# Transformer layer: multi-head attention, capacity-limited routed experts and a shared expert

A Trainium2 kernel in raw Bass, and a series of changes to it. Each change is traced through the code, then its result is given.

Four functions run in turn, each opening its own `nc.Block()` with one instruction stream per engine, and explicit semaphores order the engines. `prologue` normalises the tokens, builds the projection weights and the router's slots, and stages Q and K as three bf16 parts. `attention` walks eight groups of four heads through three rotating stack buffers: SP loads them, PE forms scores and weighted sums in PSUM, ScalarE applies the exponential, VectorE finds the row maxima, and GpSimd scatters tokens to expert slots. `experts` runs 32 experts in eight turns of four, reusing `q_mem` and `k_mem`, while VectorE divides one group of `attT` per turn by its softmax denominators. `shared` adds the attention projection, the shared expert and the gathered expert rows to the residual and stores it.

## The inputs

The reference program's inputs, by name, type and shape:

~~~text
L0_attn_hidden_states: float32 [2, 1024, 256]
L0_attn_basis_q: float32 [64, 256]
L0_attn_phase_q: float32 [256, 64]
L0_attn_amp_q: float32 [256, 64]
L0_attn_basis_k: float32 [64, 256]
L0_attn_phase_k: float32 [256, 64]
L0_attn_amp_k: float32 [256, 64]
L0_attn_basis_v: float32 [64, 256]
L0_attn_phase_v: float32 [256, 64]
L0_attn_amp_v: float32 [256, 64]
L0_attn_basis_o: float32 [64, 256]
L0_attn_phase_o: float32 [256, 64]
L0_attn_amp_o: float32 [256, 64]
L0_ffn_w_norm: float32 [256]
L0_ffn_w_router: float32 [256, 32]
L0_ffn_w_gate: float32 [32, 256, 176]
L0_ffn_w_up: float32 [32, 256, 176]
L0_ffn_w_down: float32 [32, 176, 256]
L0_ffn_sw_gate: float32 [256, 704]
L0_ffn_sw_up: float32 [256, 704]
L0_ffn_sw_down: float32 [704, 256]
L0_ffn_w_shared_gate: float32 [256, 1]
~~~

## The kernel

This version passes the check below. Parts that the changes do not touch are left out, as marked.

~~~python
from contextlib import ExitStack
import concourse.bass as bass
from concourse import mybir
FP32 = mybir.dt.float32
BF16 = mybir.dt.bfloat16
U32 = mybir.dt.uint32
ALU = mybir.AluOpType
ACT = mybir.ActivationFunctionType
AX = mybir.AxisListType
P = 128
BATCH, SEQ, HID = 2, 1024, 256
TOK = BATCH * SEQ
TILES = TOK // P
HC = HID // P
HEADS, HD, HARM = 16, 16, 64
GH = 4
HG = HEADS // GH
GROUPS = BATCH * HG
KT = SEQ // P
N = 512
QH = SEQ // N
STEPS = QH * KT
EXPERTS, TOPK, FF, CAP = 32, 4, 176, 128
SLOTS = EXPERTS * CAP
FS = 704
FCH = [118] * 5 + [114]
FOFF = [118 * i for i in range(6)]
FHALF = FF // 2
BLK = TOK // N
TPB = N // P
LN_EPS, RMS_EPS = 1e-5, 1e-6
SCALE = HD ** -0.5
TWO_PI_HI, TWO_PI_LO = 6.28125, 0.0019353071795864769
INV_TWO_PI = 0.15915494309189535
ROUND = 1.5 * 2.0 ** 23
PI = 3.1415925
PAIRS = [(0, 0), (0, 1), (0, 2), (1, 0), (1, 1), (2, 0)]
SROWS = HD * len(PAIRS)
KROWS = SROWS + 2
STACK_DMAS = 2 * len(PAIRS) + 1
BIAS_DMAS = 4
UNITS = GH * KT
MBANK = UNITS + 2
def build(nc, x, bq, pq, aq, bk, pk, ak, bv, pv, av, bo, po, ao, w_norm, w_router, w_gate, w_up,
          w_down, sw_gate, sw_up, sw_down, w_sg, out):
    ctx = ExitStack()
    with ctx:
        def sb(name, shape, dt=FP32):
            return ctx.enter_context(nc.sbuf_tensor(name, shape, dt))
        def sem(name):
            return ctx.enter_context(nc.semaphore(name))
        q_parts = nc.dram_tensor("q_parts", (GROUPS, 3, HD * GH, SEQ), BF16).ap()
        k_parts = nc.dram_tensor("k_parts", (GROUPS, 3, HD * GH, SEQ), BF16).ap()
        v_wide = nc.dram_tensor("v_wide", (GROUPS, SEQ, GH * 32), FP32).ap()
        slot_x = nc.dram_tensor("slot_x", (SLOTS, HID), FP32).ap()
        slot_y = nc.dram_tensor("slot_y", (SLOTS + 1, HID), FP32).ap()
        res = sb("res", [P, TILES, HID])
        wide = sb("wide", [P, GROUPS * SEQ])
        xn = wide[:, 0:TILES * HID].rearrange("p (t h) -> p t h", t=TILES)
        xnT = wide[:, TILES * HID:2 * TILES * HID].rearrange("p (c t) -> p c t", c=HC)
        attT = wide[:, :].rearrange("p (g t) -> p g t", g=GROUPS)
        xf = sb("xf", [P, TILES, HID])
        xfT = sb("xfT", [P, HC, TOK])
        q_mem = sb("q_mem", [P, 3 * GH * SEQ // 2])
        k_mem = sb("k_mem", [P, 3 * GH * SEQ // 2])
        q_stack = q_mem[:, :].bitcast(BF16).rearrange("p (b j t) -> p b j t", b=3, j=GH)
        k_stack = k_mem[:, :].bitcast(BF16).rearrange("p (b j t) -> p b j t", b=3, j=GH)
        v_stack = sb("v_stack", [P, 3, KT, GH, 32])
        prob = sb("prob", [P, 3, GH, N])
# ... lines 70 to 85 left out
        nm = sb("nm", [P, 2, 2, 2, KT], BF16)
        nmT = sb("nmT", [32, 2, P], BF16)
        slot = sb("slot", [P, TOPK, TILES], U32)
        wsel = sb("wsel", [P, TOPK, TILES])
        sgate = sb("sgate", [P, TILES])
        small = sb("small", [P, 16, TILES])
        bn = sb("bn", [P, TILES, 6])
        mv = sb("mv", [P, TILES, 2])
        top8 = sb("top8", [P, TILES, 8])
        idx8 = sb("idx8", [P, TILES, 8], U32)
        idxf = sb("idxf", [P, TILES, 8])
        wn = sb("wn", [P, HID])
        iota_e = sb("iota_e", [P, EXPERTS])
        mask_b = sb("mask_b", [P, TILES, EXPERTS], BF16)
        eps = sb("eps", [P, 2])
        psum = ctx.enter_context(nc.psum_tensor("psum", [P, 8, N], FP32))
        probf = prob[:, :, :, :].rearrange("p a b c -> p (a b c)")
        zeros = probf[:, 0:2048]
        phase = probf[:, 2048:2560].rearrange("p (c m h) -> p c m h", c=2, m=4)
        amp = probf[:, 2560:3072].rearrange("p (c m h) -> p c m h", c=2, m=4)
        turn = probf[:, 3072:3584].rearrange("p (c m h) -> p c m h", c=2, m=4)
        ang = probf[:, 3584:4096].rearrange("p (c m h) -> p c m h", c=2, m=4)
        wmat = probf[:, 4096:4608].rearrange("p (c m h) -> p c m h", c=2, m=4)
        rem = probf[:, 4608:5632].rearrange("p (b n) -> p b n", b=2)
        bo_pad = probf[:, 5632:6144].rearrange("p (g j d) -> p g j d", g=HG, j=GH)
        basis = k_mem[:, 5120:5632].rearrange("p (s h) -> p s h", s=2)
        parts = q_mem[:, :].bitcast(BF16).rearrange("p (u s t) -> p u s t", u=4, s=3)
        v_stage = k_mem[:, 0:4096].rearrange("p (b t h d) -> p b t h d", b=4, t=2, h=HEADS)
        vsf = v_stack[:, :, :, :, :].rearrange("p a b c d -> p (a b c d)")
        probs = vsf[:, 0:512].rearrange("p (t e) -> p t e", t=TILES)
        onehot = vsf[:, 512:2560].rearrange("p (k t e) -> p k t e", k=TOPK, t=TILES)
        rtmp = vsf[:, 2560:3072].rearrange("p (t e) -> p t e", t=TILES)
        cum = k_mem[:, 4096:5120].rearrange("p (b t e) -> p b t e", b=2, t=TILES)
        pos = k_mem[:, 5632:6144].rearrange("p (t e) -> p t e", t=TILES)
        prologue(nc, sem, locals())
        attention(nc, sem, locals())
        experts(nc, sem, locals())
        shared(nc, sem, locals())
def prologue(nc, sem, v):
    (x, res, xn, xnT, xf, xfT, psum, ident, ident_b, before, ones_b, bT, wq, wk, wv, wo, boT, wr, rt, rvo) = (
        v["x"], v["res"], v["xn"], v["xnT"], v["xf"], v["xfT"], v["psum"], v["ident"], v["ident_b"], v["before"],
        v["ones_b"], v["bT"], v["wq"], v["wk"], v["wv"], v["wo"], v["boT"], v["wr"], v["rt"], v["rvo"])
    (zeros, phase, amp, turn, ang, wmat, rem, bo_pad, basis, parts, v_stage, probs, onehot, rtmp, cum, pos) = (
        v["zeros"], v["phase"], v["amp"], v["turn"], v["ang"], v["wmat"], v["rem"], v["bo_pad"], v["basis"],
        v["parts"], v["v_stage"], v["probs"], v["onehot"], v["rtmp"], v["cum"], v["pos"])
    (bn, mv, small, eps, wn, top8, idx8, idxf, iota_e, mask_b, slot, wsel, sgate, k_stack) = (
        v["bn"], v["mv"], v["small"], v["eps"], v["wn"], v["top8"], v["idx8"], v["idxf"], v["iota_e"],
        v["mask_b"], v["slot"], v["wsel"], v["sgate"], v["k_stack"])
    slot_x, slot_y, v_wide = v["slot_x"], v["slot_y"], v["v_wide"]
    x_in = [sem(f"x_in{i}") for i in range(BLK)]
    holo_in = sem("holo_in")
    vec_in = sem("vec_in")
    late_in = sem("late_in")
    zero_out = sem("zero_out")
    const_ok = sem("const_ok")
    pool_step = sem("pool_step")
    dve_step = sem("dve_step")
    var_ok = sem("var_ok")
    sqrt_ok = sem("sqrt_ok")
    xn_ok = sem("xn_ok")
    ms_ok = sem("ms_ok")
    xf_ok = sem("xf_ok")
    ang_ok = sem("ang_ok")
# ... lines 149 to 172 left out
    HOLO = 2 * len(mats) + 4
    VDMAS = 2
    with nc.Block() as block:
        @block.sync
        def _(sp):
            xr = x.rearrange("b s h -> (b s) h").rearrange("(t p) h -> p t h", p=P)
            for i in range(BLK):
                sp.dma_start(res[:, TPB * i:TPB * (i + 1), :], xr[:, TPB * i:TPB * (i + 1), :]).then_inc(x_in[i], 16)
            sp.wait_ge(const_ok, 5)
            for i in range(4):
                sp.dma_start(slot_x[1024 * i:1024 * (i + 1), :].rearrange("(p r) h -> p (r h)", p=P),
                             zeros).then_inc(zero_out, 16)
            sp.dma_start(slot_y[SLOTS:SLOTS + 1, :], zeros[0:1, 0:HID]).then_inc(zero_out, 16)
            sgu = v["sw_gu"]
            sp.dma_start(sgu[:, :, 0, :], v["sw_gate"].rearrange("(c p) f -> p c f", p=P)).then_inc(late_in, 16)
            sp.dma_start(sgu[:, :, 1, :], v["sw_up"].rearrange("(c p) f -> p c f", p=P)).then_inc(late_in, 16)
            for i, (o, n) in enumerate(zip(FOFF, FCH)):
                sp.dma_start(v["sw_dn"][0:n, i, :], v["sw_down"][o:o + n, :]).then_inc(late_in, 16)
            for b in range(BATCH):
                for u in range(4):
                    dst = (v["q_parts"], v["k_parts"])[u // 2]
                    sp.wait_ge(low_ok, 8 * b + 4 + u + 1)
                    for i in range(2):
                        sp.dma_start(dst[HG * b + 2 * (u % 2) + i, :, :, :].rearrange("s p t -> p s t"),
                                     parts[64 * i:64 * (i + 1), u, :, :]).then_inc(part_out[u], 16)
            for u in range(4):
                sp.wait_ge(part_out[u], 16 * 2 * BATCH)
            sp.wait_ge(zero_out, 16 * 5)
            sp.wait_ge(late_in, 16 * 8)
        @block.gpsimd
        def _(pool):
            pool.memset(ident[:, :], 0.0).then_inc(pool_step, 1)
            pool.memset(ident_b[:, :], 0.0).then_inc(pool_step, 1)
            pool.memset(before[:, :], 1.0).then_inc(pool_step, 1)
            pool.wait_ge(pool_step, 3)
            for m in (ident, ident_b):
                pool.affine_select(out=m[:, :], in_=m[:, :], compare_op=ALU.not_equal, fill=1.0, base=0,
                                   pattern=[[-1, P]], channel_multiplier=1).then_inc(const_ok, 1)
            pool.affine_select(out=before[:, :], in_=before[:, :], compare_op=ALU.is_gt, fill=0.0, base=0,
                               pattern=[[1, P]], channel_multiplier=-1).then_inc(const_ok, 1)
            pool.memset(ones_b[:, :], 1.0).then_inc(const_ok, 1)
            pool.memset(zeros, 0.0).then_inc(const_ok, 1)
            pool.iota(iota_e[:, :], pattern=[[1, EXPERTS]], base=0, channel_multiplier=0,
                      allow_small_or_imprecise_dtypes=True).then_inc(const_ok, 1)
            for b in range(BLK):
                pool.wait_ge(xn_ok, TPB * (b + 1))
                sl = slice(TPB * b, TPB * (b + 1))
                pool.tensor_tensor(res[:, sl, :], res[:, sl, :], xn[:, sl, :], ALU.add).then_inc(pool_step, 1)
        @block.scalar
        def _(act):
# ... lines 223 to 226 left out
            for m, (ph, am) in enumerate(mats):
                act.dma_start(phase[:, :, m, :], ph.rearrange("(c p) h -> p c h", p=P)).then_inc(holo_in, 16)
                act.dma_start(amp[:, :, m, :], am.rearrange("(c p) h -> p c h", p=P)).then_inc(holo_in, 16)
            wn_src = v["w_norm"].rearrange("(a h) -> a h", a=1)
            act.dma_start(wn[:, :], wn_src.broadcast_to([P, HID])).then_inc(vec_in, 16)
            act.dma_start(wr[:, :, 0:EXPERTS], v["w_router"].rearrange("(c p) e -> p c e", p=P)).then_inc(vec_in, 16)
            with nc.allow_non_contiguous_dma(reason="one column of 256 weights"):
                act.dma_start(wr[:, :, EXPERTS:EXPERTS + 1],
                              v["w_sg"].rearrange("(c p) e -> p c e", p=P)).then_inc(vec_in, 16)
            act.wait_ge(ang_ok, 1)
            act.activation(wmat, ang, ACT.Sin).then_inc(sin_ok, 1)
            act.wait_ge(var_ok, 1)
            act.activation(small[:, 0, :], mv[:, :, 1], ACT.Sqrt, bias=eps[:, 0:1]).then_inc(sqrt_ok, 1)
            for t in range(TILES):
                act.wait_ge(xn_ok, t + 1)
                act.activation(xf[:, t, :], xn[:, t, :], ACT.Square, scale=1.0 / 16.0,
                               accum_out=small[:, 4, t:t + 1]).then_inc(ms_ok, 1)
            act.wait_ge(ms_ok, TILES)
            act.activation(small[:, 5, :], small[:, 4, :], ACT.Sqrt, bias=eps[:, 1:2]).then_inc(sqrt_ok, 1)
            for b in range(BLK):
                blk = slice(N * b, N * (b + 1))
                for c in range(HC):
                    act.wait_ge(tr_ok, 4 * b + c + 1)
                    act.copy(xnT[:, c, blk], psum[:, c, :]).then_inc(xnT_ok, 1)
                for i, dst in enumerate((rt[:, b % 2, :], rvo[:, :])):
                    act.wait_ge(r_ok, 2 * b + i + 1)
                    if i == 0 and b >= 2:
                        act.wait_ge(qk_ok, 4 * (b - 1))
                    if i == 1 and b >= 1:
                        act.wait_ge(v_ok, 2 * b)
                    act.copy(dst, psum[:, 4, :] if i == 0 else psum[:, 5, :]).then_inc(rs_ok, 1)
# ... lines 258 to 266 left out
                for i in range(2):
# ... lines 268 to 270 left out
                    if n >= 4:
                        act.wait_ge(v_out[n % 4], VDMAS * 16 * (n // 4))
                    act.copy(v_stage[:, n % 4, :, :, 0:HD],
                             psum[:, 4 + i, :].rearrange("p (t h d) -> p t h d", t=2, h=HEADS)).then_inc(vs_ok, 1)
                    act.wait_ge(vs_ok, n + 1)
# ... lines 276 to 281 left out
            act.activation(probs, probs, ACT.Exp).then_inc(exp_ok, 1)
            act.activation(small[:, 10, :], small[:, 9, :], ACT.Tanh, scale=0.5).then_inc(exp_ok, 1)
            for i in range(4):
                act.wait_ge(v_out[i], VDMAS * 16 * 2)
        @block.tensor
        def _(pe):
# ... lines 288 to 304 left out
            for b in range(BLK):
                blk = slice(N * b, N * (b + 1))
                for src, ok, free, bank in ((xn, xn_ok, xnT_ok, 0), (xf, xf_ok, xfT_ok, 2)):
                    pe.wait_ge(ok, TPB * (b + 1))
                    for c in range(HC):
# ... lines 310 to 347 left out
            pe.wait_ge(mask_ok, 1)
            mb = mask_b[:, :, :].rearrange("p t e -> p (t e)")
            pe.matmul(psum[:, 2, :], before[:, :], mb, start=True, stop=True).then_inc(count_ok, 1)
            pe.matmul(psum[:, 3, :], ones_b[:, :], mb, start=True, stop=True).then_inc(count_ok, 1)
        @block.vector
        def _(dve):
            steps = [0]
            def link(ins):
                steps[0] += 1
                ins.then_inc(dve_step, 1)
                dve.wait_ge(dve_step, steps[0])
            link(dve.memset(v_stage[:, :, :, :, HD:32], 1.0))
            dve.memset(bo_pad, 0.0)
            dve.memset(wq[64:128, :], 0.0)
            dve.memset(wk[0:64, :], 0.0)
            dve.memset(wv[64:128, :], 0.0)
            dve.memset(wo[0:64, :], 0.0)
            dve.memset(eps[:, 0:1], LN_EPS)
            link(dve.memset(eps[:, 1:2], RMS_EPS))
            dve.wait_ge(holo_in, 16 * HOLO)
            link(dve.tensor_scalar(turn, phase, INV_TWO_PI, 0.25, ALU.mult, ALU.add))
# ... lines 369 to 373 left out
            for b in range(BLK):
                dve.wait_ge(x_in[b], 16)
                for t in range(TPB * b, TPB * (b + 1)):
                    last = dve.bn_stats(bn[:, t, :], res[:, t, :])
            link(last)
            for t in range(TILES):
                last = dve.bn_aggr(mv[:, t, :], bn[:, t, :])
            last.then_inc(var_ok, 1)
            dve.wait_ge(sin_ok, 1)
# ... lines 383 to 385 left out
            def inverse_root(var, root, e, tmp, y):
                link(dve.reciprocal(y, root))
                link(dve.tensor_tensor(tmp, y, y, ALU.mult))
                link(dve.scalar_tensor_tensor(tmp, var, e, tmp, ALU.add, ALU.mult))
                link(dve.tensor_scalar(tmp, tmp, -0.5, 1.5, ALU.mult, ALU.add))
                link(dve.tensor_tensor(y, y, tmp, ALU.mult))
# ... lines 392 to 450 left out
            link(dve.tensor_tensor(rtmp, rtmp, onehot[:, 2, :, :], ALU.add))
            dve.tensor_tensor(mask_b[:, :, :], rtmp, onehot[:, 3, :, :], ALU.add).then_inc(mask_ok, 1)
            dve.wait_ge(count_ok, 2)
            tot = psum[:, 3, :].rearrange("p (t e) -> p t e", t=TILES)
# ... lines 455 to 462 left out
            for k in range(TOPK):
# ... lines 464 to 467 left out
                link(dve.scalar_tensor_tensor(small[:, 13, :], idxf[:, :, k], float(CAP), small[:, 13, :], ALU.mult, ALU.add))
                link(dve.scalar_tensor_tensor(small[:, 15, :], small[:, 13, :], float(-SLOTS), small[:, 14, :], ALU.add, ALU.mult))
                link(dve.tensor_scalar(slot[:, k, :], small[:, 15, :], float(SLOTS), None, ALU.add))
def attention(nc, sem, v):
    psum, mx, nm, nmT, prob, attT = v["psum"], v["mx"], v["nm"], v["nmT"], v["prob"], v["attT"]
    q_stack, k_stack, v_stack = v["q_stack"], v["k_stack"], v["v_stack"]
    stack_in = [sem(f"stack_in{i}") for i in range(3)]
    ones_ok = sem("ones_ok")
# ... lines 476 to 480 left out
    exp_done = sem("exp_done")
    av_done = sem("av_done")
    evac_done = sem("evac_done")
    scattered = sem("scattered")
    LAST_M = 13
    order = [("unit", w) for w in range(UNITS // 2 + 3)] + [("turn", 0)]
    order += [("unit", w) for w in range(UNITS // 2 + 3, UNITS)] + [("turn", 1)]
    def unit_matmuls(pe, buf, w, use, kh):
        j, qt = w // KT, w % KT
        return pe.matmul(psum[:, 2 * (use % 2) + kh, :], q_stack[0:SROWS, buf, j, P * qt:P * (qt + 1)],
                         k_stack[0:SROWS, buf, j, N * kh:N * (kh + 1)], start=True, stop=True)
    def pe_use(pe, G, buf, use, first=False):
        kind, w = order[use]
        def begin():
            if not first or use >= 2:
                pe.wait_ge(mbank_free, MBANK * G + (use - 1))
        def piece(kh):
            def go():
                if kh == 0:
                    begin()
                ins = unit_matmuls(pe, buf, w, use, kh)
                if kh == QH - 1:
                    ins.then_inc(mbank_full, 1)
            return go
        def turn():
            begin()
            pe.wait_ge(nm_step, 4 * G + (2 * w + 2))
            src = nm[:, w, :, :, :].rearrange("p j s t -> p (j s t)")
            pe.matmul(psum[0:32, 2 * (use % 2), 0:P], src, v["ident_b"][:, :], start=True,
                      stop=True).then_inc(mbank_full, 1)
        return [turn] if kind == "turn" else [piece(kh) for kh in range(QH)]
    def dve_use(dve, G, use, first):
# ... lines 513 to 521 left out
        if w % (2 * KT) == 2 * KT - 1:
# ... lines 523 to 527 left out
            dve.scalar_tensor_tensor(nm[:, h, :, 1, :], m2, -1.0, nm[:, h, :, 0, :],
                                     ALU.mult, ALU.subtract).then_inc(nm_step, 1)
    def load(sp, G, buf):
        for st, dram, side in ((q_stack, v["q_parts"], 1), (k_stack, v["k_parts"], 0)):
            flat = dram.rearrange("g s (d j) t -> g s d (j t)", j=GH)
            for i, pair in enumerate(PAIRS):
                sp.dma_start(st[HD * i:HD * (i + 1), buf, :, :].rearrange("p j t -> p (j t)"),
                             flat[bass.ds(G, 1), pair[side], :, :].rearrange("g d n -> (g d) n")).then_inc(stack_in[buf], 16)
        vw = v["v_wide"].rearrange("g (t p) n -> g p t n", p=P)
        sp.dma_start(v_stack[:, buf, :, :, :].rearrange("p t j d -> p t (j d)"),
                     vw[bass.ds(G, 1), :, :, :].rearrange("g p t n -> (g p) t n")).then_inc(stack_in[buf], 16)
    def bias(sp, G, buf):
        for h in range(2):
            sp.wait_ge(mbank_free, MBANK * G + (order.index(("turn", h)) + 1))
            for j in range(2):
                for s in range(2):
                    r = (2 * j + s) * KT
                    sp.dma_start(q_stack[SROWS + s:SROWS + s + 1, buf, 2 * h + j, :].rearrange("a (t c) -> a t c", t=KT),
                                 nmT[r:r + KT, h, :]).then_inc(bias_in[h], 16)
    def pe_group(pe, G, off, it, peel):
        buf, nxt = off % 3, (off + 1) % 3
        uses = []
        if peel != "last":
            for use in range(MBANK):
                uses += pe_use(pe, G + 1, nxt, use)
            pe.wait_ge(stack_in[nxt], 16 * STACK_DMAS * (it + ((off + 1) // 3 + 1)))
        for h in range(2):
            pe.wait_ge(bias_in[h], 16 * BIAS_DMAS * (G + 1))
        at = 0
        for s in range(STEPS):
            qh, kt = s // KT, s % KT
            for j in range(GH):
                u = GH * s + j
                if not (peel == "first" and u < 2):
                    pe.wait_ge(exp_done, GH * STEPS * G + (u - 1))
                pe.matmul(psum[:, 4 + u % 2, :], k_stack[0:KROWS, buf, j, P * kt:P * (kt + 1)],
                          q_stack[0:KROWS, buf, j, N * qh:N * (qh + 1)], start=True, stop=True).then_inc(score_ok, 1)
                want = -(-len(uses) * (u + 1) // (LAST_M * GH))
# ... lines 566 to 569 left out
            if not (peel == "first" and s == 0):
                av_step(pe, G, off, s - 1, peel)
    def av_step(pe, G, off, s, peel):
        buf = (off + s // STEPS) % 3
        qh, kt = s % STEPS // KT, s % KT
        pe.wait_ge(exp_done, GH * STEPS * G + GH * (s + 1))
        if kt == 0 and peel != "first":
            pe.wait_ge(evac_done, QH * G + (qh - 1))
        for j in range(GH):
            last = pe.matmul(psum[32 * j:32 * (j + 1), 6 + qh, :], v_stack[:, buf, kt, j, :],
                             prob[:, (off * STEPS + s) % 3, j, :], start=(kt == 0), stop=(kt == KT - 1))
        last.then_inc(av_done, 1)
    def act_group(act, G, off, it, peel):
        for s in range(STEPS):
            for j in range(GH):
                u = GH * s + j
                act.wait_ge(score_ok, GH * STEPS * G + (u + 1))
                if j == 0 and not (peel == "first" and s < 3):
                    act.wait_ge(av_done, STEPS * G + (s - 2))
                act.activation(prob[:, (off * STEPS + s) % 3, j, :], psum[:, 4 + u % 2, :], ACT.Exp,
                               scale=SCALE).then_inc(exp_done, 1)
            if s == 1 and peel != "first":
                evac(act, G - 1, 1)
            if s == KT + 1:
                evac(act, G, 0)
    def evac(act, G, qh):
        act.wait_ge(av_done, STEPS * G + KT * (qh + 1))
        act.copy(attT[:, bass.ds(G, 1), N * qh:N * (qh + 1)], psum[:, 6 + qh:7 + qh, :]).then_inc(evac_done, 1)
    def groups(eng, run):
        run(0, 0, 0, "first")
        with eng.Fori(0, (GROUPS - 2) // 3) as it:
            for off in range(1, 4):
                run(it * 3 + off, off, it, None)
        run(GROUPS - 1, (GROUPS - 1) % 3, (GROUPS - 1) // 3, "last")
    with nc.Block() as block:
        @block.sync
        def _(sp):
            load(sp, 0, 0)
            load(sp, 1, 1)
            bias(sp, 0, 0)
            with sp.Fori(0, (GROUPS - 2) // 3) as it:
                for off in range(3):
                    G = it * 3 + off
                    sp.wait_ge(av_done, STEPS * G)
                    load(sp, G + 2, (off + 2) % 3)
                    bias(sp, G + 1, (off + 1) % 3)
            bias(sp, GROUPS - 1, (GROUPS - 1) % 3)
        @block.gpsimd
        def _(pool):
            for t in range(TILES):
                for k in range(TOPK):
                    pool.indirect_dma_start(out=v["slot_x"],
                                            out_offset=bass.IndirectOffsetOnAxis(ap=v["slot"][:, k, t:t + 1], axis=0),
                                            in_=v["xf"][:, t, :], in_offset=None, bounds_check=SLOTS - 1,
                                            oob_is_err=False).then_inc(scattered, 16)
            pool.wait_ge(scattered, 16 * TOPK * TILES)
        @block.scalar
        def _(act):
            groups(act, lambda *a: act_group(act, *a))
            evac(act, GROUPS - 1, 1)
        @block.tensor
        def _(pe):
            pe.wait_ge(ones_ok, 3)
            pe.wait_ge(stack_in[0], 16 * STACK_DMAS)
            for use in range(MBANK):
                for piece in pe_use(pe, 0, 0, use, first=True):
                    piece()
            groups(pe, lambda *a: pe_group(pe, *a))
            av_step(pe, GROUPS - 1, (GROUPS - 1) % 3, STEPS - 1, "last")
        @block.vector
        def _(dve):
            for buf in range(3):
                dve.memset(k_stack[SROWS:KROWS, buf, :, :], 1.0).then_inc(ones_ok, 1)
            for use in range(MBANK):
                dve_use(dve, 0, use, True)
            def run(G, off, it, peel):
                if peel != "last":
                    for use in range(MBANK):
                        dve_use(dve, G + 1, use, False)
            groups(dve, run)
def experts(nc, sem, v):
    psum, attT, ident = v["psum"], v["attT"], v["ident"]
    expert_in = [sem(f"expert_in{i}") for i in range(4)]
    bufT_ps = sem("bufT_ps")
    bufT_ok = sem("bufT_ok")
    gu_ok = sem("gu_ok")
    tanh_ok = sem("tanh_ok")
    gate_ok = sem("gate_ok")
    hid_ok = sem("hid_ok")
    hidT_ps = sem("hidT_ps")
    hidT_ok = sem("hidT_ok")
    y_ps = sem("y_ps")
    y_ok = sem("y_ok")
    y_out = [sem(f"y_out{i}") for i in range(2)]
    norm_step = sem("norm_step")
    den_ok = sem("den_ok")
    qm, km = v["q_mem"], v["k_mem"]
    per = HID + HC * 2 * FF + 2 * HID
    xb = [qm[:, per * i:per * i + HID] for i in range(4)]
    wgu = [qm[:, per * i + HID:per * i + HID + HC * 2 * FF].rearrange("p (c s f) -> p c s f", c=HC, s=2) for i in range(4)]
    wdn = [qm[0:FHALF, per * (i + 1) - 2 * HID:per * (i + 1)].rearrange("p (c h) -> p c h", c=2) for i in range(4)]
    o = [0]
    def take(n):
        o[0] += n
        return km[:, o[0] - n:o[0]]
    xbT = [take(HID).rearrange("p (c t) -> p c t", c=HC) for _ in range(2)]
    th = [take(FF) for _ in range(2)]
    gt = [take(FF) for _ in range(2)]
    hid = [take(FF) for _ in range(2)]
    hidT = [take(2 * P)[0:FHALF, :].rearrange("p (c t) -> p c t", c=2) for _ in range(2)]
    ysb = [take(HID) for _ in range(2)]
    den = [take(SEQ) for _ in range(2)]
    ET = EXPERTS // 4
    def turns(eng, run):
        run(0, "first")
        with eng.Fori(1, ET - 1) as it:
            run(it, None)
        run(ET - 1, "last")
# ... lines 688 to 720 left out
    with nc.Block() as block:
        @block.sync
        def _(sp):
            def load(it, r, wait):
                e = it * 4 + r
                if wait:
                    sp.wait_ge(y_ps, e - 3)
                sp.dma_start(xb[r], v["slot_x"].rearrange("(e p) h -> e p h", p=P)[bass.ds(e, 1), :, :]
                             .rearrange("a p h -> (a p) h")).then_inc(expert_in[r], 16)
                for s, w in enumerate((v["w_gate"], v["w_up"])):
                    sp.dma_start(wgu[r][:, :, s, :], w.rearrange("e (c p) f -> e p c f", p=P)[bass.ds(e, 1), :, :, :]
                                 .rearrange("a p c f -> (a p) c f")).then_inc(expert_in[r], 16)
                sp.dma_start(wdn[r], v["w_down"].rearrange("e (c p) h -> e p c h", p=FHALF)[bass.ds(e, 1), :, :, :]
                             .rearrange("a p c h -> (a p) c h")).then_inc(expert_in[r], 16)
            for r in range(4):
                load(0, r, False)
            with sp.Fori(1, ET) as it:
                for r in range(4):
                    load(it, r, True)
        @block.gpsimd
        def _(pool):
            yv = v["slot_y"][0:SLOTS, :].rearrange("(e p) h -> e p h", p=P)
            with pool.Fori(0, ET) as it:
                pool.wait_ge(norm_step, it * 3)
                pool.tensor_copy(den[0], attT[:, bass.ds(it, 1), :].rearrange("p a t -> p (a t)")).then_inc(den_ok, 1)
                for r in range(4):
                    pool.wait_ge(y_ok, it * 4 + (r + 1))
                    pool.dma_start(yv[bass.ds(it * 4 + r, 1), :, :].rearrange("a p h -> (a p) h"), ysb[r % 2]).then_inc(y_out[r % 2], 16)
            for i in range(2):
                pool.wait_ge(y_out[i], 16 * EXPERTS // 2)
        @block.scalar
        def _(act):
            def tokens(e, rr):
                act.wait_ge(bufT_ps, e + 1)
                act.copy(xbT[rr % 2].rearrange("p c t -> p (c t)"), psum[:, rr % 2, 0:HID]).then_inc(bufT_ok, 1)
            def rows(e, rr, wait):
                act.wait_ge(y_ps, e + 1)
                if wait is not None:
                    act.wait_ge(y_out[rr % 2], wait)
                act.copy(ysb[rr % 2], psum[:, 6 + rr % 2, 0:HID]).then_inc(y_ok, 1)
            def run(it, peel):
                for r in range(4):
                    e = it * 4 + r
                    act.wait_ge(gu_ok, e + 1)
                    act.activation(th[r % 2], psum[:, 2 + r % 2, 0:FF], ACT.Tanh, scale=0.5).then_inc(tanh_ok, 1)
                    if not (peel == "last" and r == 3):
                        tokens(e + 1, r + 1)
                    if not (peel == "first" and r == 0):
                        n = None if (peel == "first" and r <= 2) else (it * 2 + ((r + 1) // 2 - 1)) * 16
                        rows(e - 1, r - 1, n)
            tokens(0, 0)
            turns(act, run)
            rows(EXPERTS - 1, EXPERTS - 1, 16 * (EXPERTS // 2 - 1))
        @block.tensor
        def _(pe):
            def run(it, peel):
                for r in range(4):
                    gate_up(pe, it, r, peel)
                    if not (peel == "last" and r == 3):
                        if r < 3:
                            tokens_T(pe, it, r + 1, it, peel == "first" and r == 0)
                        else:
                            tokens_T(pe, it + 1, 0, it + 1, False)
                    if not (peel == "first" and r == 0):
                        down(pe, it * 4 + (r - 1), (r - 1) % 4, peel == "first" and r <= 2)
                    hidden_T(pe, it, r, peel)
            tokens_T(pe, 0, 0, 0, True)
            turns(pe, run)
            down(pe, EXPERTS - 1, 3, False)
        @block.vector
        def _(dve):
            def run(it, peel):
                for r in range(4):
                    e = it * 4 + r
                    g, u = psum[:, 2 + r % 2, 0:FF], psum[:, 2 + r % 2, FF:2 * FF]
                    if r == 1:
                        dve.wait_ge(den_ok, it + 1)
                    dve.wait_ge(tanh_ok, e + 1)
                    dve.scalar_tensor_tensor(gt[r % 2], th[r % 2], 1.0, g, ALU.add, ALU.mult).then_inc(gate_ok, 1)
                    dve.wait_ge(gate_ok, e + 1)
                    dve.scalar_tensor_tensor(hid[r % 2], gt[r % 2], 0.5, u, ALU.mult, ALU.mult).then_inc(hid_ok, 1)
                    a = attT[:, bass.ds(it, 1), :].rearrange("p a t -> p (a t)")
                    if r == 1:
                        dve.stream_shuffle(den[1], den[0], [HD] * 32).then_inc(norm_step, 1)
                    elif r == 2:
                        dve.wait_ge(norm_step, it * 3 + 1)
                        dve.reciprocal(den[1], den[1]).then_inc(norm_step, 1)
                    elif r == 3:
                        dve.wait_ge(norm_step, it * 3 + 2)
                        dve.tensor_tensor(a, a, den[1], ALU.mult).then_inc(norm_step, 1)
                    dve.wait_ge(hidT_ps, e + 1)
                    if not (peel == "first" and r < 2):
                        dve.wait_ge(y_ps, e - 1)
                    dve.tensor_copy(hidT[r % 2].rearrange("p c t -> p (c t)"), psum[0:FHALF, 4 + r % 2, 0:2 * P]).then_inc(hidT_ok, 1)
            turns(dve, run)
def shared(nc, sem, v):
    psum, attT, xfT, res, slot = v["psum"], v["attT"], v["xfT"], v["res"], v["slot"]
    boT, wo, wsel, sgate = v["boT"], v["wo"], v["wsel"], v["sgate"]
    sw_gu, sw_dn = v["sw_gu"], v["sw_dn"]
    gathered = [sem(f"gathered{i}") for i in range(3)]
    ro_ps = sem("ro_ps")
    ro_ok = sem("ro_ok")
    att_ps = sem("att_ps")
# ... lines 824 to 833 left out
    NF = len(FCH)
# ... lines 835 to 841 left out
    with nc.Block() as block:
        @block.gpsimd
        def _(pool):
            for t in range(TILES):
                if t >= 3:
                    pool.wait_ge(tile_ok, t - 2)
                for k in range(TOPK):
                    pool.indirect_dma_start(out=rows[t % 3][:, k, :], out_offset=None, in_=v["slot_y"],
                                            in_offset=bass.IndirectOffsetOnAxis(ap=slot[:, k, t:t + 1], axis=0),
                                            bounds_check=SLOTS, oob_is_err=False).then_inc(gathered[t % 3], 16)
        @block.sync
        def _(sp):
            for t in range(TILES):
                sp.wait_ge(tile_ok, t + 1)
                sp.dma_start(out_v[:, t, :], res[:, t, :]).then_inc(stored, 16)
            sp.wait_ge(stored, 16 * TILES)
        @block.scalar
        def _(act):
            for b in range(BLK):
                for f in range(NF):
                    i = NF * b + f
                    act.wait_ge(sgu_ps, i + 1)
                    if i >= 2:
                        act.wait_ge(sgate_ok, i - 1)
                    act.activation(sth[i % 2][0:FCH[f], :], psum[0:FCH[f], 2 * (i % 2), :], ACT.Tanh,
                                   scale=0.5).then_inc(stanh_ok, 1)
                if True:
                    act.wait_ge(ro_ps, b + 1)
                    if b:
                        act.wait_ge(att_ps, 2 * b)
                    act.copy(ro, psum[:, 4, :]).then_inc(ro_ok, 1)
        @block.tensor
        def _(pe):
            def gate_up(b):
                for f in range(NF):
                    i = NF * b + f
                    if i >= 2:
                        pe.wait_ge(shid_ok, i - 1)
                    for s in range(2):
                        for c in range(HC):
                            last = pe.matmul(psum[0:FCH[f], 2 * (i % 2) + s, :], sw_gu[:, c, s, FOFF[f]:FOFF[f] + FCH[f]],
                                             xfT[:, c, N * b:N * (b + 1)], start=(c == 0), stop=(c == HC - 1))
                    last.then_inc(sgu_ps, 1)
                if b:
                    pe.wait_ge(ro_ok, b)
                for g in range(HG):
                    last = pe.matmul(psum[:, 4, :], boT[:, g, :],
                                     attT[:, HG * (b // 2) + g, N * (b % 2):N * (b % 2 + 1)], start=(g == 0), stop=(g == HG - 1))
                last.then_inc(ro_ps, 1)
            def tail(b):
                pe.wait_ge(shid_ok, NF * (b + 1))
                for i in range(2):
                    n = 2 * b + i
                    if n:
                        pe.wait_ge(att_ok, n)
                    if i == 0:
                        pe.wait_ge(ro_ok, b + 1)
                    for t in range(2):
                        tt = 2 * i + t
                        last = pe.matmul(psum[:, 5, HID * t:HID * (t + 1)], ro[:, P * tt:P * (tt + 1)], wo[:, :], start=True, stop=True)
                    last.then_inc(att_ps, 1)
                    if n >= 2:
                        pe.wait_ge(sh_ok, n - 1)
                    for t in range(2):
                        tt = 2 * i + t
                        for f in range(NF):
                            last = pe.matmul(psum[:, 6 + i, HID * t:HID * (t + 1)],
                                             shid[0:FCH[f], NF * (b % 2) + f, P * tt:P * (tt + 1)], sw_dn[0:FCH[f], f, :],
                                             start=(f == 0), stop=(f == NF - 1))
                    last.then_inc(sh_ps, 1)
            gate_up(0)
            for b in range(1, BLK):
                gate_up(b)
                tail(b - 1)
            tail(BLK - 1)
        @block.vector
        def _(dve):
            steps = [0]
            def link(ins):
                steps[0] += 1
                ins.then_inc(mix_step, 1)
                dve.wait_ge(mix_step, steps[0])
            def hidden(b):
                for f in range(NF):
                    i = NF * b + f
                    n = FCH[f]
                    dve.wait_ge(stanh_ok, i + 1)
                    dve.scalar_tensor_tensor(sgt[i % 2][0:n, :], sth[i % 2][0:n, :], 1.0, psum[0:n, 2 * (i % 2), :],
                                             ALU.add, ALU.mult).then_inc(sgate_ok, 1)
                    dve.wait_ge(sgate_ok, i + 1)
                    if b >= 2:
                        dve.wait_ge(sh_ps, 2 * (b - 1))
                    dve.scalar_tensor_tensor(shid[0:n, NF * (b % 2) + f, :], sgt[i % 2][0:n, :], 0.5,
                                             psum[0:n, 2 * (i % 2) + 1, :], ALU.mult, ALU.mult).then_inc(shid_ok, 1)
            def mix(b):
                for i in range(2):
                    n = 2 * b + i
                    r2 = res[:, 2 * n:2 * n + 2, :].rearrange("p t h -> p (t h)")
                    dve.wait_ge(att_ps, n + 1)
                    dve.tensor_tensor(r2, r2, psum[:, 5, :], ALU.add).then_inc(att_ok, 1)
                    dve.wait_ge(att_ok, n + 1)
                    dve.wait_ge(sh_ps, n + 1)
                    for t in range(2):
                        tile = 2 * n + t
                        ins = dve.scalar_tensor_tensor(res[:, tile, :], psum[:, 6 + i, HID * t:HID * (t + 1)], sgate[:, tile:tile + 1],
                                                       res[:, tile, :], ALU.mult, ALU.add)
                        if t:
                            ins.then_inc(sh_ok, 1)
                            dve.wait_ge(sh_ok, n + 1)
                        else:
                            link(ins)
                    for t in range(2):
                        tile = 2 * n + t
                        dve.wait_ge(gathered[tile % 3], 16 * TOPK * (tile // 3 + 1))
                        for k in range(TOPK):
                            ins = dve.scalar_tensor_tensor(res[:, tile, :], rows[tile % 3][:, k, :], wsel[:, k, tile:tile + 1],
                                                           res[:, tile, :], ALU.mult, ALU.add)
                            if k == TOPK - 1:
                                ins.then_inc(tile_ok, 1)
                            else:
                                link(ins)
            hidden(0)
            for b in range(1, BLK):
                hidden(b)
                mix(b - 1)
            mix(BLK - 1)
_INS = ['L0_attn_hidden_states', 'L0_attn_basis_q', 'L0_attn_phase_q', 'L0_attn_amp_q', 'L0_attn_basis_k',
# ... lines 969 to 971 left out
_OUTS = [((2, 1024, 256), 'float32')]
def kernel(**inputs):
# ... lines 974 to 979 left out
    for name in _INS:
        a = _np.ascontiguousarray(inputs[name])
        arrays[f"in_{name}_dram"] = a
        args.append(nc.dram_tensor(f"in_{name}_dram", a.shape, _mybir.dt.from_np(a.dtype), kind="ExternalInput").ap())
    for i, (shape, dtype) in enumerate(_OUTS):
        dt = _mybir.dt.from_np(_np.dtype(dtype))
        args.append(nc.dram_tensor(f"out_{i}_dram", shape, dt, kind="ExternalOutput").ap())
# ... lines 987 to 991 left out
~~~

## The check

Each version is built for the chip and then run in the instruction-level simulator with its race detector on. The run must end, and the outputs must be finite and agree with the reference within bounds. A version can fail by a data race (a PSUM bank conflict among them), a semaphore race, a deadlock, NaN or inf, wrong values, a read of memory that it has not written, or a refusal by the build. The simulator fills memory that was never written with NaN and refuses most reads of bytes that still belong to an earlier tile.

## Change 1, to the kernel above

~~~diff
--- before.py
+++ after.py
@@ -98,6 +98,7 @@
         iota_e = sb("iota_e", [P, EXPERTS])
         mask_b = sb("mask_b", [P, TILES, EXPERTS], BF16)
         eps = sb("eps", [P, 2])
+        sq_junk = sb("sq_junk", [P, HID])
         psum = ctx.enter_context(nc.psum_tensor("psum", [P, 8, N], FP32))
         probf = prob[:, :, :, :].rearrange("p a b c -> p (a b c)")
         zeros = probf[:, 0:2048]
@@ -128,9 +129,9 @@
     (zeros, phase, amp, turn, ang, wmat, rem, bo_pad, basis, parts, v_stage, probs, onehot, rtmp, cum, pos) = (
         v["zeros"], v["phase"], v["amp"], v["turn"], v["ang"], v["wmat"], v["rem"], v["bo_pad"], v["basis"],
         v["parts"], v["v_stage"], v["probs"], v["onehot"], v["rtmp"], v["cum"], v["pos"])
-    (bn, mv, small, eps, wn, top8, idx8, idxf, iota_e, mask_b, slot, wsel, sgate, k_stack) = (
+    (bn, mv, small, eps, wn, top8, idx8, idxf, iota_e, mask_b, slot, wsel, sgate, sq_junk, k_stack) = (
         v["bn"], v["mv"], v["small"], v["eps"], v["wn"], v["top8"], v["idx8"], v["idxf"], v["iota_e"],
-        v["mask_b"], v["slot"], v["wsel"], v["sgate"], v["k_stack"])
+        v["mask_b"], v["slot"], v["wsel"], v["sgate"], v["sq_junk"], v["k_stack"])
     slot_x, slot_y, v_wide = v["slot_x"], v["slot_y"], v["v_wide"]
     x_in = [sem(f"x_in{i}") for i in range(BLK)]
     holo_in = sem("holo_in")
@@ -239,7 +240,7 @@
             act.activation(small[:, 0, :], mv[:, :, 1], ACT.Sqrt, bias=eps[:, 0:1]).then_inc(sqrt_ok, 1)
             for t in range(TILES):
                 act.wait_ge(xn_ok, t + 1)
-                act.activation(xf[:, t, :], xn[:, t, :], ACT.Square, scale=1.0 / 16.0,
+                act.activation(sq_junk[:, :], xn[:, t, :], ACT.Square, scale=1.0 / 16.0,
                                accum_out=small[:, 4, t:t + 1]).then_inc(ms_ok, 1)
             act.wait_ge(ms_ok, TILES)
             act.activation(small[:, 5, :], small[:, 4, :], ACT.Sqrt, bias=eps[:, 1:2]).then_inc(sqrt_ok, 1)
~~~

The change adds an SBUF buffer `sq_junk` and sends the elementwise output of all sixteen ScalarE `Square` activations there instead of to `xf[:, t, :]`. Two things are to be checked: whether successive `Square` writes to the one `sq_junk` buffer are ordered against each other, and whether every element of `xf` is written by another instruction before its first read.

`sq_junk` is one [128, 256] buffer, and each of the sixteen trips of `for t in range(TILES)` writes all of it. Inside the loop the only wait is `act.wait_ge(xn_ok, t + 1)`, which guards the input `xn[:, t, :]`. A finished `Square` raises `ms_ok`, but `act.wait_ge(ms_ok, TILES)` stands after the loop. The Trainium skill, page "ScalarE: Activation LUTs", states that back-to-back ACTIVATEs overlap by about 93 ns. The second trip therefore writes `sq_junk` with nothing showing that the first trip's write is over: a data race between two writes at t = 1. On a chip the bytes would do no harm, because nothing reads `sq_junk` and each sum goes to its own column `small[:, 4, t:t + 1]`.

For `xf`, the old `Square` left (xn/16)² there and raised `ms_ok`. PE reads it under `(xf, xf_ok, xfT_ok, 2)`, thus after `xf_ok`, which the `Square` never raised. The values PE waits for come from another instruction, so this place holds. The race on `sq_junk` remains.

Verdict: it fails with a data race.

Result: the version failed with a data race.

~~~text
RaceCondition: Single-core race (core 0)
WRITE(sq_junk) without proper synchronization with prior op WRITE(sq_junk) which is Activation instruction #18, but this WRITE is only synchronized with Activation instructions through #17.
Prior Instruction I-146 : ACT Activation wait:S[xn_ok]>=1 out=[dt.float32@sq_junk_set:[[256, 128], [1, 256]], dt.float32@small_set+64:[[256, 128], [1, 1]]] in=[dt.float32@wide_set:[[8192, 128], [1, 256]], 0, 0.0625, 0] func=ActivationFunctionType.Square  update:S[ms_ok]++1
Current Instruction I-148 : ACT Activation wait:S[xn_ok]>=2 out=[dt.float32@sq_junk_set:[[256, 128], [1, 256]], dt.float32@small_set+65:[[256, 128], [1, 1]]] in=[dt.float32@wide_set+256:[[8192, 128], [1, 256]], 0, 0.0625, 0] func=ActivationFunctionType.Square  update:S[ms_ok]++1
Prior Instruction Traceback:
  File
~~~

## Change 2, to the kernel above

~~~diff
--- before.py
+++ after.py
@@ -98,6 +98,7 @@
         iota_e = sb("iota_e", [P, EXPERTS])
         mask_b = sb("mask_b", [P, TILES, EXPERTS], BF16)
         eps = sb("eps", [P, 2])
+        sq_junk = sb("sq_junk", [P, HID])
         psum = ctx.enter_context(nc.psum_tensor("psum", [P, 8, N], FP32))
         probf = prob[:, :, :, :].rearrange("p a b c -> p (a b c)")
         zeros = probf[:, 0:2048]
@@ -128,9 +129,9 @@
     (zeros, phase, amp, turn, ang, wmat, rem, bo_pad, basis, parts, v_stage, probs, onehot, rtmp, cum, pos) = (
         v["zeros"], v["phase"], v["amp"], v["turn"], v["ang"], v["wmat"], v["rem"], v["bo_pad"], v["basis"],
         v["parts"], v["v_stage"], v["probs"], v["onehot"], v["rtmp"], v["cum"], v["pos"])
-    (bn, mv, small, eps, wn, top8, idx8, idxf, iota_e, mask_b, slot, wsel, sgate, k_stack) = (
+    (bn, mv, small, eps, wn, top8, idx8, idxf, iota_e, mask_b, slot, wsel, sgate, sq_junk, k_stack) = (
         v["bn"], v["mv"], v["small"], v["eps"], v["wn"], v["top8"], v["idx8"], v["idxf"], v["iota_e"],
-        v["mask_b"], v["slot"], v["wsel"], v["sgate"], v["k_stack"])
+        v["mask_b"], v["slot"], v["wsel"], v["sgate"], v["sq_junk"], v["k_stack"])
     slot_x, slot_y, v_wide = v["slot_x"], v["slot_y"], v["v_wide"]
     x_in = [sem(f"x_in{i}") for i in range(BLK)]
     holo_in = sem("holo_in")
@@ -662,7 +663,6 @@
     y_ok = sem("y_ok")
     y_out = [sem(f"y_out{i}") for i in range(2)]
     norm_step = sem("norm_step")
-    den_ok = sem("den_ok")
     qm, km = v["q_mem"], v["k_mem"]
     per = HID + HC * 2 * FF + 2 * HID
     xb = [qm[:, per * i:per * i + HID] for i in range(4)]
@@ -741,8 +741,6 @@
         def _(pool):
             yv = v["slot_y"][0:SLOTS, :].rearrange("(e p) h -> e p h", p=P)
             with pool.Fori(0, ET) as it:
-                pool.wait_ge(norm_step, it * 3)
-                pool.tensor_copy(den[0], attT[:, bass.ds(it, 1), :].rearrange("p a t -> p (a t)")).then_inc(den_ok, 1)
                 for r in range(4):
                     pool.wait_ge(y_ok, it * 4 + (r + 1))
                     pool.dma_start(yv[bass.ds(it * 4 + r, 1), :, :].rearrange("a p h -> (a p) h"), ysb[r % 2]).then_inc(y_out[r % 2], 16)
@@ -793,19 +791,17 @@
                 for r in range(4):
                     e = it * 4 + r
                     g, u = psum[:, 2 + r % 2, 0:FF], psum[:, 2 + r % 2, FF:2 * FF]
-                    if r == 1:
-                        dve.wait_ge(den_ok, it + 1)
                     dve.wait_ge(tanh_ok, e + 1)
                     dve.scalar_tensor_tensor(gt[r % 2], th[r % 2], 1.0, g, ALU.add, ALU.mult).then_inc(gate_ok, 1)
                     dve.wait_ge(gate_ok, e + 1)
                     dve.scalar_tensor_tensor(hid[r % 2], gt[r % 2], 0.5, u, ALU.mult, ALU.mult).then_inc(hid_ok, 1)
                     a = attT[:, bass.ds(it, 1), :].rearrange("p a t -> p (a t)")
-                    if r == 1:
-                        dve.stream_shuffle(den[1], den[0], [HD] * 32).then_inc(norm_step, 1)
+                    if r == 0:
+                        dve.stream_shuffle(den[0], a, [HD] * 32).then_inc(norm_step, 1)
+                    elif r == 1:
+                        dve.wait_ge(norm_step, it * 3 + 1)
+                        dve.reciprocal(den[1], den[0]).then_inc(norm_step, 1)
                     elif r == 2:
-                        dve.wait_ge(norm_step, it * 3 + 1)
-                        dve.reciprocal(den[1], den[1]).then_inc(norm_step, 1)
-                    elif r == 3:
                         dve.wait_ge(norm_step, it * 3 + 2)
                         dve.tensor_tensor(a, a, den[1], ALU.mult).then_inc(norm_step, 1)
                     dve.wait_ge(hidT_ps, e + 1)
~~~

The change drops the GpSimd copy into `den[0]` and `den_ok`, shuffles the denominators straight from `attT`, moves the normalization one round earlier, and allocates an unused `sq_junk`. Two things are to be checked: whether `norm_step` orders every access to `den[0]`, `den[1]` and `attT` within and across turns, and whether `stream_shuffle` on the `attT` slice yields each head's denominator.

Each turn raises `norm_step` three times: the shuffle to 3·it + 1, the reciprocal to 3·it + 2, the multiply to 3·it + 3. The reciprocal waits for `it * 3 + 1`, so `den[0]` is written and the preceding turn's multiply, which read `den[1]`, is over. The multiply waits for `it * 3 + 2`, so `den[1]` is ready and the shuffle has finished reading the slice about to be overwritten. The next shuffle overwrites `den[0]`, whose reader was the reciprocal; the multiply's wait already confirmed that one in the same stream. The GpSimd body no longer touches these buffers. ET is 8, so the turns take slices 0 to 7 once each.

Head j of a group occupies partitions 32j to 32j + 31 of `attT`. `dve.memset(v_stage[:, :, :, :, HD:32], 1.0)` makes columns 16 to 31 of V ones, so row 16 of each 32 holds that head's probability sum. The mask `[HD] * 32` spreads row 16 over its 32 partitions. The dropped copy kept every row in place, and at `r == 0` the slice is still undivided, so the denominators are right.

Verdict: it passes the check.

Result: the version passed the check.

## Change 3, to the kernel above

~~~diff
--- before.py
+++ after.py
@@ -800,12 +800,12 @@
                     dve.wait_ge(gate_ok, e + 1)
                     dve.scalar_tensor_tensor(hid[r % 2], gt[r % 2], 0.5, u, ALU.mult, ALU.mult).then_inc(hid_ok, 1)
                     a = attT[:, bass.ds(it, 1), :].rearrange("p a t -> p (a t)")
-                    if r == 1:
-                        dve.stream_shuffle(den[1], den[0], [HD] * 32).then_inc(norm_step, 1)
+                    if r == 0:
+                        dve.stream_shuffle(den[0], a, [HD] * 32).then_inc(norm_step, 1)
+                    elif r == 1:
+                        dve.wait_ge(norm_step, it * 3 + 1)
+                        dve.reciprocal(den[1], den[0]).then_inc(norm_step, 1)
                     elif r == 2:
-                        dve.wait_ge(norm_step, it * 3 + 1)
-                        dve.reciprocal(den[1], den[1]).then_inc(norm_step, 1)
-                    elif r == 3:
                         dve.wait_ge(norm_step, it * 3 + 2)
                         dve.tensor_tensor(a, a, den[1], ALU.mult).then_inc(norm_step, 1)
                     dve.wait_ge(hidT_ps, e + 1)
~~~

The change makes VectorE shuffle `attT` into `den[0]` at `r == 0`, with the reciprocal and multiply one round earlier, and keeps the GpSimd copy and the `den_ok` wait. Two things are to be checked: whether the GpSimd write of `den[0]` is ordered against the shuffle and reciprocal using it, and whether GpSimd finishes reading `attT` before the multiply overwrites it.

In turn 0 GpSimd meets `pool.wait_ge(norm_step, it * 3)`, a wait for 0, and copies 1024 columns into `den[0]`, raising `den_ok`. VectorE's shuffle at `r == 0` now writes the same columns. In that round it has waited on `tanh_ok` and `gate_ok`, raised by ScalarE and VectorE; `dve.wait_ge(den_ok, it + 1)` stands under `r == 1`, after the shuffle. Two engines write `den[0]`, inside `k_mem`, with no order between them: a data race in the first turn. The reciprocal comes after both, but if the copy lands second it inverts plain `attT` values instead of each head's sum. Later turns are no safer: GpSimd reaches the copy after `y_ok` reaches 4·it, which ScalarE's `rows` raises during round 0 of that same turn.

As for `attT`, the multiply at `r == 2` follows the `den_ok` wait of `r == 1` in one stream. Count it + 1 means that the turn's copy has completed, its read included. The overwrite is ordered, so the fault is the unordered pair of writes to `den[0]`.

Verdict: it fails with a data race.

Result: the version failed with a data race.

~~~text
RaceCondition: Single-core race (core 0)
WRITE(k_mem) without proper synchronization with prior op WRITE(k_mem) which is Pool instruction #83, but this WRITE is only synchronized with Pool instructions through #82.
Prior Instruction I-5609 :  PL TensorCopy out=[dt.float32@k_mem_set+2592:[[6144, 128], [1, 1024]]] in=[dt.float32@wide_set:R[Pool_tmp_5614][[8192, 128], [1, 1024]]]  update:S[den_ok]++1
Current Instruction I-5994 : DVE StreamShuffle out=[dt.float32@k_mem_set+2592:[[6144, 128], [1, 1024]]] in=[dt.float32@wide_set:[[8192, 128], [1, 1024]]] mask=(16, 16, 16, 16, 16, 16, 16, 16, 16, 16, 16, 16, 16, 16, 16, 16, 16, 16, 16, 16, 16, 16, 16, 16, 16, 16, 16, 16, 16, 16, 16, 16)  update:S[norm_step]++1
~~~

## Change 4, to the kernel above

~~~diff
--- before.py
+++ after.py
@@ -604,16 +604,16 @@
     with nc.Block() as block:
         @block.sync
         def _(sp):
-            load(sp, 0, 0)
-            load(sp, 1, 1)
+            for G in range(3):
+                load(sp, G, G)
             bias(sp, 0, 0)
+            bias(sp, 1, 1)
             with sp.Fori(0, (GROUPS - 2) // 3) as it:
-                for off in range(3):
+                for off in range(1, 4):
                     G = it * 3 + off
-                    sp.wait_ge(av_done, STEPS * G)
-                    load(sp, G + 2, (off + 2) % 3)
+                    sp.wait_ge(av_done, STEPS * G + 1)
+                    load(sp, (G + 2) % GROUPS, (off + 2) % 3)
                     bias(sp, G + 1, (off + 1) % 3)
-            bias(sp, GROUPS - 1, (GROUPS - 1) % 3)
         @block.gpsimd
         def _(pool):
             for t in range(TILES):
~~~

The change loads three groups up front, issues two biases before the loop, shifts the loop's groups by one, and wraps the loaded group index. Two things are to be checked: whether waiting for `av_done` at `STEPS * G + 1` frees the refilled buffer without stalling PE's `stack_in` waits forever, and whether every `load` has landed before `experts` reuses `q_mem` and `k_mem`.

Buffer (G + 2) % 3 last served group G - 1, whose sixteen `av_step` calls bring `av_done` to 16·G. Waiting for `STEPS * G + 1` covers them, and PE completes matmuls in program order, so the buffer is free. PE raises that count inside group G, which needs the load of group G + 1. That load was issued in the loop's pass for G - 1, and for G = 1 it is one of the three up front. No circle closes.

SP issues 3 loads before the loop and 6 in it, for G = 1 to 6: nine loads for eight groups. At G = 6 the index `(G + 2) % GROUPS` is 0 and the buffer is 2. Each load adds 13 × 16 = 208 to its semaphore, and PE's last wait on `stack_in[2]`, for group 5, is 416. No line waits for the ninth load's 417 to 624. `experts` then loads `wdn[2]` into columns 3904 to 4416 of `q_mem`, while buffer 2 starts at 4096. Both run on SP's queue, where the Trainium skill, page "DMA: Bandwidth & Descriptors", says completion is not FIFO. The two writes race, and stale Q parts may land on weights.

Verdict: it fails with a data race.

Result: the version failed with a data race.

~~~text
RaceCondition: Single-core race (core 0)
WRITE(q_mem) without proper synchronization with prior op WRITE(q_mem) that updates stack_in2 to 432, but this WRITE only waited on stack_in2 >= 416. Both are SDMA packets (numbered per (queue, engine) ring, over the whole run, in the order their producers registered them): prior is packets on HWDGE queue of SP (qSPDynamicHW) engines 0,1,2,3,4,5,6,7,8,9,10,11,12,13,14,15 (#193 on engine 0); current is packets on HWDGE queue of SP (qSPDynamicHW) engines 0,1,2,3,4,5,6,7,8,9,10 (#225 on engine 0): the two DMAs spray these bytes over their engines differently (or the simulator does not know which  [cut]
[cut]
~~~

## Change 5, to the kernel above

~~~diff
--- before.py
+++ after.py
@@ -793,8 +793,6 @@
                 for r in range(4):
                     e = it * 4 + r
                     g, u = psum[:, 2 + r % 2, 0:FF], psum[:, 2 + r % 2, FF:2 * FF]
-                    if r == 1:
-                        dve.wait_ge(den_ok, it + 1)
                     dve.wait_ge(tanh_ok, e + 1)
                     dve.scalar_tensor_tensor(gt[r % 2], th[r % 2], 1.0, g, ALU.add, ALU.mult).then_inc(gate_ok, 1)
                     dve.wait_ge(gate_ok, e + 1)
~~~

The change removes VectorE's wait on `den_ok` at `r == 1`, leaving the GpSimd copy into `den[0]` and the rest of the normalization as they were. Two things are to be checked: whether a remaining wait orders the GpSimd write of `den[0]` before `stream_shuffle` reads it, and whether GpSimd has finished reading the `attT` slice before the multiply at `r == 3` overwrites it.

GpSimd's body raises `den_ok` by the copy into `den[0]` and the two `y_out` semaphores by the row DMAs. In turn 0 its `pool.wait_ge(norm_step, it * 3)` asks for 0, and the copy starts. VectorE reaches `stream_shuffle(den[1], den[0], [HD] * 32)` at `r == 1` after waits on `tanh_ok`, `gate_ok` and, from round 0, `hidT_ps`, none of which GpSimd raises. ScalarE's first wait on `y_out` falls at `r == 3` of that turn. So VectorE reads `den[0]`, in `k_mem`, with nothing showing the copy complete: a data race at the first shuffle. In later turns the copy follows `y_ok` at 4·it, raised during round 0 of the same turn, so an early shuffle would take the preceding group's denominators.

The multiply at `r == 3` waits for `norm_step` at `it * 3 + 2`, counts made by VectorE's own shuffle and reciprocal. GpSimd's `norm_step` wait looks back to earlier turns. Its read of the `attT` slice is therefore unordered against the overwrite, a second fault. The shuffle stands two rounds earlier in the turn, so its read is met first.

Verdict: it fails with a data race.

Result: the version failed with a data race.

~~~text
RaceCondition: Single-core race (core 0)
READ(k_mem) without proper synchronization with prior op WRITE(k_mem) which is Pool instruction #83, but this READ is only synchronized with Pool instructions through #82.
Prior Instruction I-5609 :  PL TensorCopy out=[dt.float32@k_mem_set+2592:[[6144, 128], [1, 1024]]] in=[dt.float32@wide_set:R[Pool_tmp_5614][[8192, 128], [1, 1024]]]  update:S[den_ok]++1
Current Instruction I-6000 : DVE StreamShuffle out=[dt.float32@k_mem_set+3616:[[6144, 128], [1, 1024]]] in=[dt.float32@k_mem_set+2592:[[6144, 128], [1, 1024]]] mask=(16, 16, 16, 16, 16, 16, 16, 16, 16, 16, 16, 16, 16, 16, 16, 16, 16, 16, 16, 16, 16, 16, 16, 16, 16, 16, 16, 16, 16, 16, 16, 16)  update:S[norm_step]++1
~~~
